# A change to a kernel

A Trainium2 kernel in raw Bass. Each change is traced through the code before it is run; then its result is given, and at the end why.

## The kernel

This version passes the check below. Parts that the changes do not touch are left out, as marked.

~~~python
import math
from contextlib import ExitStack
import concourse.bass as bass
from concourse import mybir
F32 = mybir.dt.float32
F32R = mybir.dt.float32r
I16 = mybir.dt.int16
U16 = mybir.dt.uint16
ALU = mybir.AluOpType
ACT = mybir.ActivationFunctionType
AX = mybir.AxisListType
P = 128
D = 256
DC = D // P
B = 16
T = 256
TT = T // P
S = 77
# ... lines 19 to 26 left out
HID1 = 1024
# ... lines 28 to 54 left out
def stacked_attention(nc, env, wqkv, wo, bq, bk, bv, gbias, gate, picks, ctx_t, x_in):
# ... lines 56 to 68 left out
    T0, T1, MX, PV, S0, S1, O0, O1 = banks
# ... lines 70 to 77 left out
    with ctx:
        def sb(name, shape, dt=F32):
            return ctx.enter_context(nc.sbuf_tensor(f"a0_{name}", shape, dt))
        def sem(name):
            sems.append(nc.alloc_semaphore(f"a0_{name}"))
            return sems[-1]
# ... lines 84 to 159 left out
        with setup:
            def tmp(name, shape, dt=F32):
                return setup.enter_context(nc.sbuf_tensor(f"a0_{name}", shape, dt))
# ... lines 163 to 189 left out
            def _(sp):
                for n, cols in enumerate(W_PARTS):
                    sp.dma_start(w_raw[:, :, cols], wqkv[:, cols].rearrange("(c p) n -> p c n", p=P),
                                 ).then_inc(w_in[n], 16)
                    if n == 0:
                        for i, (n0, nn) in enumerate(KN):
                            sp.dma_start(c_raw[:, :, n0:n0 + nn],
                                         ctx_t[:, n0:n0 + nn].rearrange("(c p) n -> p c n", p=P)).then_inc(c_in[i], 16)
                        load(sp, 0, 0)
                sp.dma_start(wo_raw[:], wo.rearrange("(c p) n -> p c n", p=P)).then_inc(o_in, 16)
                sp.dma_start(bo_raw[:], gbias).then_inc(small_in, 16)
                sp.dma_start(gate_raw[:], gate).then_inc(small_in, 16)
                sp.dma_start(pick_raw[:], picks).then_inc(small_in, 16)
                sp.dma_start(bqk[:, 0, :], bq).then_inc(small_in, 16)
                sp.dma_start(bqk[:, 1, :], bk).then_inc(small_in, 16)
                sp.dma_start(bv_all[:], bv).then_inc(small_in, 16)
                load(sp, 1, 1)
                sp.wait_ge(k_cleared, 2)
                for part, (keys, ready) in enumerate(((k_hi, k_rounded), (k_lo, k_done))):
                    sp.wait_ge(ready, len(KJ))
                    sp.dma_start(keys_dram[part].rearrange("b r c s -> r b (c s)"),
                                 keys[:].bitcast(F32).rearrange("r b c s -> r b (c s)")).then_inc(kb_stored, 16)
            @block.gpsimd
            def _(pool):
                pool.memset(minus_half[:], -0.5).then_inc(ln_cleared, 1)
                pool.memset(eps[:], LN_EPS).then_inc(ln_cleared, 1)
                pool.memset(zero[:], 0.0).then_inc(ln_cleared, 1)
                pool.wait_ge(ln_cleared, 3)
                for keys in (k_hi, k_lo):
                    pool.memset(keys[:, :, :, S:SE].bitcast(F32), 0.0).then_inc(k_cleared, 1)
                pool.memset(pick[:].bitcast(F32), 0.0).then_inc(cleared, 1)
                pool.memset(kb[:].bitcast(F32), 0.0).then_inc(cleared, 1)
                pool.memset(mt[:].bitcast(F32), 0.0).then_inc(cleared, 1)
                pool.memset(values[:], 0.0).then_inc(v_cleared, 1)
                pool.wait_ge(v_cleared, 1)
                pool.memset(values[:, :, :, d:DV], 1.0).then_inc(v_cleared, 1)
                ln_inverse(pool, 0)
            @block.scalar
            def _(act):
# ... lines 229 to 242 left out
                for n, (_, c, n0, nn) in enumerate(KJ):
                    act.wait_ge(k_sum, n + 1)
                    act.activation(k_hi[:, n0 // S:(n0 + nn) // S, c, 0:S],
                                   k_banks[n % NKB][:, 0:nn].rearrange("p (b s) -> p b s", s=S), ACT.Identity,
                                   bias=bqk[:, 1, c:c + 1]).then_inc(k_rounded, 1)
# ... lines 248 to 250 left out
            def _(dve):
# ... lines 252 to 266 left out
                for n, (_, c, n0, nn) in enumerate(KJ):
                    dve.wait_ge(k_rounded, n + 1)
                    at = slice(n0 // S, (n0 + nn) // S)
# ... lines 270 to 274 left out
                for b in range(B):
                    dve.wait_ge(v_sum, b + 1)
                    src = (S0, S1)[b % 2][0:S, 0:inner].rearrange("p (h v) -> p h v", h=HEADS)
# ... lines 278 to 330 left out
        FT = HID0 // P
# ... lines 332 to 419 left out
        block = ctx.enter_context(nc.Block())
        @block.sync
        def _(sp):
# ... lines 423 to 428 left out
            def step(what, b, par):
# ... lines 430 to 437 left out
                elif what in ("k0", "k1"):
# ... lines 439 to 445 left out
                    for group in range(3):
                        rows = slice(32 * group + d * a, 32 * group + d * (a + 1))
                        src = keys_dram[group // 2, bass.ds(b, 1), a * P // 2:(a + 1) * P // 2, :, :]
# ... lines 449 to 476 left out
        def _(pool):
            def step(what, b, par):
                if what == "ln":
                    ln_inverse(pool, b)
                elif what == "xn":
                    add_bias(pool, b)
                elif what == "st1":
                    pool.wait_ge(n_stats, b + 1)
                    if not (isinstance(b, int) and b == 0):
                        pool.wait_ge(n_xn, b)
                    pool.tensor_tensor(nmean2[:], zero[:], mv2[:, :, 0], ALU.subtract)
                    pool.tensor_tensor(var2[:], mv2[:, :, 1], eps[:], ALU.add).then_inc(n_eps, 1)
                    pool.wait_ge(n_eps, b + 1)
                    pool.tensor_tensor(rstd2[:], var2[:], minus_half[:], ALU.pow).then_inc(n_rstd, 1)
                    pool.wait_ge(n_rstd, b + 1)
                    pool.tensor_tensor(nmr2[:], nmean2[:], rstd2[:], ALU.mult).then_inc(n_nmr, 1)
                    pool.tensor_tensor(env["rstd_all"][:, bass.ds(b * TT, TT)], rstd2[:], zero[:], ALU.add)
                    pool.tensor_tensor(env["nmr_all"][:, bass.ds(b * TT, TT)], nmean2[:], rstd2[:],
                                       ALU.mult).then_inc(n_kept, 1)
            add_bias(pool, 0)
            slots(pool, POOL_SLOT, step, POOL_EARLY)
        @block.scalar
        def _(act):
            def step(what, b, par):
# ... lines 501 to 503 left out
                elif what == "q1":
# ... lines 505 to 507 left out
                    for c in range(C):
                        last = act.activation(q_hi[:, par, c, :], T0[:, c * T:(c + 1) * T], ACT.Identity,
                                              bias=bqk[:, 0, c:c + 1])
# ... lines 511 to 622 left out
        def _(pe):
            def step(what, b, par):
# ... lines 625 to 633 left out
                elif what[:4] == "turn":
# ... lines 635 to 640 left out
                    for k, (tile, col) in enumerate(FW_TURNS[n][0]):
                        at = tile * D + col
# ... lines 643 to 732 left out
def late_tensors(nc, late):
# ... lines 734 to 744 left out
    for name, shape, _ in shapes:
# ... lines 746 to 748 left out
    for name, shape, dt in reversed(shapes):
        stack = late["stack"] if name.split("_")[0] in ("rest", "wo", "wq", "values") else late["made_from"]
        if name == "wv_lo":
            late["kz0"] = late["stack"].enter_context(nc.sbuf_tensor("a1_kz0", [P, C, 2, S], F32R, side="right"))
        late[name] = stack.enter_context(nc.sbuf_tensor(f"a1_{name}", shape, dt, side="right"))
    late["inner"], late["heads"] = inner, heads
    late["k_dram"] = nc.dram_tensor("a1_key_spill", (P, 2, C, B * S), F32, kind="Internal").ap()
    late["v_dram"] = nc.dram_tensor("a1_value_spill", (B * S, heads * dv), F32, kind="Internal").ap()
    late["sems"] = [nc.alloc_semaphore(f"a1_{x}") for x in ("values_in0", "values_in1", "pick_in")]
    late["values_in"], late["pick_in"] = late["sems"][0:2], late["sems"][2]
    late["pick_raw"] = late["rest"][:, 0:heads * (S + S % 2)].rearrange("p (a c s) -> p a c s", c=C, s=S + S % 2)
def late_attention(nc, env, gbias, gate):
# ... lines 761 to 763 left out
    HPC = P // d
# ... lines 765 to 771 left out
    T0, T1, X0, X1, S0, S1, O0, O1 = banks
# ... lines 773 to 782 left out
    with ctx:
        def sb(name, shape, dt=F32, side="left"):
            return ctx.enter_context(nc.sbuf_tensor(f"a1_{name}", shape, dt, side=side))
        def sem(name):
            sems.append(nc.alloc_semaphore(f"a1_{name}"))
            return sems[-1]
# ... lines 789 to 868 left out
        block = ctx.enter_context(nc.Block())
# ... lines 870 to 943 left out
        def _(act):
            def pick(n):
                act.activation(kb[:, n, :, 1, :, :], late["pick_raw"][:, :, :, 0:S], ACT.Copy).then_inc(picked, 1)
            def step(what, b, par):
# ... lines 948 to 1009 left out
                elif what[:4] == "turn":
                    n = int(what[4])
                    c, t0 = nxt.TURNS[n]
# ... lines 1013 to 1037 left out
        def _(dve):
            dve.sem_inc(x_updated, 1)
            def step(what, b, par):
# ... lines 1041 to 1093 left out
                elif what[:4] == "turn":
                    n = int(what[4])
                    c, t0 = nxt.TURNS[n]
# ... lines 1097 to 1119 left out
                elif what in ("q0", "q1"):
                    n = int(what[1])
                    dve.wait_ge(q_rounded, b * NP + n + 1)
                    at = slice(2 * n, 2 * n + 2)
                    for a in range(HPC):
                        hi = q_hi[own[a], at, :].rearrange("p a b -> p (a b)").bitcast(F32)
# ... lines 1126 to 1134 left out
                elif what in ("at0", "at1"):
                    n = int(what[2])
                    dve.wait_ge(at_rounded, b * NP + n + 1)
                    at = slice(2 * n, 2 * n + 2)
# ... lines 1139 to 1154 left out
        def _(pe):
            def step(what, b, par):
# ... lines 1157 to 1167 left out
                elif what[:4] == "turn":
                    n = int(what[4])
                    c, t0 = nxt.TURNS[n]
# ... lines 1171 to 1212 left out
                elif what in ("mx0", "mx1", "mx2", "mx3"):
# ... lines 1214 to 1225 left out
                    for n in range(h0 // HPC, h0 // HPC + 2):
                        at = (HPC * n - h0) * S
# ... lines 1228 to 1297 left out
def quantised_ffn(nc, env, gate, butterfly):
    bf = butterfly
    xres, banks, ident = env["xres"], env["banks"], env["ident"]
    T0, T1, X0, X1, S0, S1, O0, O1 = banks
    FT = HID0 // P
    G = NT * P // GT
    sems = []
    ctx = ExitStack()
    with ctx:
        def sb(name, shape, dt=F32):
            return ctx.enter_context(nc.sbuf_tensor(f"f0_{name}", shape, dt))
        def sem(name):
            sems.append(nc.alloc_semaphore(f"f0_{name}"))
            return sems[-1]
        scales = sb("scales", [P, 5])
        codes = sb("codes", [P, 5])
        small = sb("small", [P, 6])
# ... lines 1315 to 1320 stand in the diff
        late = env["late"]
        hid_stack = ExitStack()
        hid = hid_stack.enter_context(nc.sbuf_tensor("f0_hid", [P, B, FT, T], F32, side="right"))
        HT = HID1 // P
        TOP = HT.bit_length() - 1
        LOW = P.bit_length() - 1
        top_coef = sb("top_coef", [P, 2, TOP, 2, HT])
        NG = 32
        GW = FT * NT * P // NG
# ... lines 1330 to 1337 left out
        NCH = 24
        CW = FT * NT * P // NCH
        NR = 3
        uback = [spent[0][:, n * CW:(n + 1) * CW].bitcast(F32) for n in range(NR)]
        u_flat = env["u_dram"].rearrange("p b f t -> p (b f t)")
        u_back = [sem(f"u_back{n}") for n in range(NR)]
        u_sent = [sem(f"u_sent{n}") for n in range(4)]
        def fetch_up(sp, i):
            sp.dma_start(uback[i % NR], u_flat[:, i * CW:(i + 1) * CW]).then_inc(u_back[i % NR], 16)
# ... lines 1347 to 1365 left out
        def top_stage(pool, y, own, pair, net, i, multiplied, added, at):
# ... lines 1367 to 1382 left out
            pool.wait_ge(added, at + 1)
        with ExitStack() as ph:
            def tmp(name, shape, dt=F32):
                return ph.enter_context(nc.sbuf_tensor(f"f0_{name}", shape, dt))
# ... lines 1387 to 1392 left out
            NU = 4
            GATES = G * FT
# ... lines 1395 to 1398 left out
            gcode = tmp("gcode", [P, 3, GW], I16)
            top = tmp("top", [P, 1])
            top_code = tmp("top_code", [P, 1], I16)
            top_sig = tmp("top_sig", [P, 1])
            top_scode = tmp("top_scode", [P, 1], U16)
            x_scaled, x_coded, x_float, xt_ready, xt_rounded, xt_split = (sem(x) for x in (
                "x_scaled", "x_coded", "x_float", "xt_ready", "xt_rounded", "xt_split"))
            x_saved, x_back = ([sem(f"{x}{par}") for par in range(2)] for x in ("x_saved", "x_back"))
            prods, stored, g_maxed, u_maxed = (sem(x) for x in ("prods", "stored", "g_maxed", "u_maxed"))
# ... lines 1408 to 1413 stand in the diff
            QW = D // 4
            z_top = ubuf[:].rearrange("p n t -> p (n t)").rearrange("p (t d) -> p t d", d=D)
# ... lines 1416 to 1423 stand in the diff
            block = ph.enter_context(nc.Block())
            @block.vector
            def _(dve):
                def split(g):
                    for c in range(DC):
                        dve.wait_ge(xt_rounded, g * DC + c + 1)
                        dve.tensor_tensor(xt_lo[:, g % 2, c, :], (T0, T1)[c][:, :],
                                          xt_hi[:, g % 2, c, :].bitcast(F32), ALU.subtract).then_inc(xt_split, 1)
                def up_max(u):
                    dve.wait_ge(stored, GATES + u + 2)
                    dve.tensor_reduce(amax[:, 1, u // FT, u % FT:u % FT + 2], ubuf[:, u % NU:u % NU + 2, :], AX.X,
                                      ALU.max, apply_absolute_value=True).then_inc(u_maxed, 1)
                def gate(i):
                    dve.wait_ge(sig_ready, i + 1)
                    dve.tensor_scalar(scode[:, i % 2, :], sig[:, i % 2, :], 65536.0, None,
                                      ALU.mult).then_inc(scoded, 1)
# ... lines 1440 to 1447 left out
                dve.tensor_scalar(x_step[:], env["rstd_all"][:], codes[:, SX:SX + 1], None, ALU.mult).then_inc(x_scaled, 1)
                dve.tensor_scalar(x_start[:], env["nmr_all"][:], codes[:, SX:SX + 1], None, ALU.mult).then_inc(x_scaled, 1)
# ... lines 1450 to 1519 left out
            def _(act):
# ... lines 1521 to 1533 left out
                def turned(g):
                    if g >= 2:
                        act.wait_ge(x_saved[g % 2], 32 * (g // 2))
                    for c in range(DC):
                        act.wait_ge(xt_ready, g * DC + c + 1)
                        act.activation(xt_hi[:, g % 2, c, :], (T0, T1)[c][:, :], ACT.Copy).then_inc(xt_rounded, 1)
# ... lines 1540 to 1558 left out
                for g in range(G):
                    for f in range(FT):
                        if f == 1 and g + 1 < G:
                            turned(g + 1)
                        if f == 3 and g + 2 < G:
# ... lines 1564 to 1569 stand in the diff
                act.activation(warm[:], tg[:], ACT.Sigmoid)
                act.wait_ge(z_sent, 16)
                for u in range(GATES):
                    m = GATES + u
                    act.wait_ge(prods, m + 1)
                    if u >= NU:
                        act.wait_ge(u_sent[u % NU], 16 * (u // NU))
                        act.wait_ge(u_maxed, (u - NU) // 2 + 1)
                    act.activation(ubuf[:, u % NU, :], mm[m % 6][:, :], ACT.Copy).then_inc(stored, 1)
# ... lines 1579 to 1588 left out
                        sigmoid(i)
            @block.gpsimd
# ... lines 1591 to 1596 stand in the diff
                for n, (q, i) in enumerate(stages):
                    top_stage(pool, z_top[:, :, q * QW:(q + 1) * QW], z_parts[:, 0, :, :], z_parts[:, 1, :, :], 1, i,
# ... lines 1599 to 1606 stand in the diff
                sp.wait_ge(z_add, 4 * TOP)
                sp.dma_start(bf["w2_dram"], z_top).then_inc(z_sent, 16)
                for u in range(GATES):
                    k, f = u // FT, u % FT
                    if f == 0 and 1 <= k < G - 1:
                        sp.wait_ge(prods, GATES + k * FT)
                        if k == 1:
                            for par in range(2):
                                sp.wait_ge(x_saved[par], 16 * (G - 2))
                        g, par = ORDER[k + 1], (k + 1) % 2
                        for part, tile in enumerate((xt_hi, xt_lo)):
                            sp.dma_start(tile[:, par, :, :].bitcast(F32), x_dram[g, part]).then_inc(x_back[par], 16)
                    sp.wait_ge(stored, GATES + u + 1)
# ... lines 1620 to 1660 stand in the diff
            @block.sync
            def _(sp):
                def u_in(i):
                    before = i - NR
                    if before in DVE_CODES:
                        sp.wait_ge(u_coded, DVE_CODES.index(before) + 1)
# ... lines 1667 to 1725 stand in the diff
                    act.wait_ge(u_back[i % NR], 16 * (i // NR + 1))
                    act.activation(ucode[:, i % 2, :], uback[i % NR], ACT.Identity,
                                   scale=codes[:, SU:SU + 1]).then_inc(ucoded, 1)
                def chunk(i):
                    if i >= 2:
                        act.wait_ge(multiplied, i - 1)
                    if i not in DVE_CODES:
                        u_code(i)
# ... lines 1734 to 1751 stand in the diff
                def o_max(i):
                    dve.wait_ge(multiplied, i + 1)
                    dve.tensor_reduce(cmax[:, NG + 1 + i:NG + 2 + i], part(i), AX.X, ALU.max,
                                      apply_absolute_value=True).then_inc(d_maxed, 1)
                dve.tensor_copy(unit[:, SU:SU + 1], scales[:, SX:SX + 1])
# ... lines 1757 to 1761 left out
                dve.tensor_scalar(minus[:], codes[:, S2:S2 + 1], -1.0, None, ALU.mult).then_inc(d_scale, 1)
                dve.tensor_tensor(unit[:, SO:SO + 1], scales[:, S2:S2 + 1], scales[:, SU:SU + 1], ALU.mult)
                for i in range(NCH):
                    if i in DVE_CODES:
                        dve.wait_ge(u_coded, DVE_CODES.index(i) + 1)
                    dve.wait_ge(g2coded, i + 1)
                    dve.tensor_tensor(part(i), gcode[:, i % 2, :], ucode[:, i % 2, :],
                                      ALU.mult).then_inc(multiplied, 1)
                    if i + 1 in DVE_CODES:
                        if i > 0:
                            dve.wait_ge(multiplied, i)
                        dve.wait_ge(u_back[(i + 1) % NR], 16 * ((i + 1) // NR + 1))
                        if i == 0:
                            for n in range(len(u_sent)):
                                dve.wait_ge(u_sent[n], 16 * GATES // len(u_sent))
# ... lines 1777 to 1783 left out
        with ExitStack() as ph:
# ... lines 1785 to 1792 left out
            def c_raw(n):
                b0, nb = GROUPS[n]
                at = DC * b0 * S
                return late["raw"][:, at:at + DC * nb * S].rearrange("p (c n) -> p c n", c=DC)
            def raw_of(name):
                at = {"wk": 0, "wq": 0, "wv": DC * inner, "wo": DC * inner}[name]
# ... lines 1799 to 1801 left out
            ocode = ph.enter_context(nc.sbuf_tensor("f0_ocode", [P, 2, FT, T], I16))
            o_hi, o_lo = (x.rearrange("p (n f t) -> p n f t", n=2, f=FT) for x in spent)
# ... lines 1804 to 1808 left out
            NSTAGE = 3
            k_stage = z[:].rearrange("p t d -> p (t d)")[:, 0:24 * S].bitcast(F32R).rearrange(
# ... lines 1811 to 1816 stand in the diff
                "ocoded", "o_rounded", "o_split", "down", "e_added"))
            c_in = [sem(f"c_in{n}") for n in range(len(GROUPS))]
# ... lines 1819 to 1824 left out
            block = ph.enter_context(nc.Block())
            ybank = [X0, X1, S0, S1]
# ... lines 1827 to 1832 stand in the diff
                    for k in range(2):
                        tiles = slice(k * HT // 2, (k + 1) * HT // 2)
# ... lines 1835 to 1850 left out
                pool.tensor_tensor(first.nmr[:], first.nmean[:], first.rstd[:], ALU.mult).then_inc(first.ln_nmr, 1)
            @block.sync
            def _(sp):
                cols = {"wq": slice(0, inner), "wk": slice(inner, 2 * inner), "wv": slice(2 * inner, 3 * inner)}
                def weight(name):
                    sp.wait_ge(ocoded, late[f"{name}_free"])
                    src = late["wo"] if name == "wo" else late["wqkv"][:, cols[name]]
                    sp.dma_start(raw_of(name), src.rearrange("(c p) n -> p c n", p=P)).then_inc(l_in[name], 16)
# ... lines 1859 to 1864 left out
                def save_values(i):
                    sp.wait_ge(v_done, i + 1)
                    at = v_rows(i)
                    sp.dma_start(late["v_dram"][at, :],
                                 v_stage[0:at.stop - at.start, i % NSTAGE, :, :].rearrange("p h v -> p (h v)"),
                                 ).then_inc(v_saved[i % NSTAGE], 16)
                def fetch_values(half, stored):
                    for n in range(NSTAGE):
                        sp.wait_ge(v_saved[n], 16 * ((stored + NSTAGE - 1 - n) // NSTAGE))
                    sp.wait_ge(ocoded, late["values_free"])
                    bs = slice(half * B // 2, (half + 1) * B // 2)
# ... lines 1876 to 1881 stand in the diff
                    src = late["ctx_t"][:, b0 * S:(b0 + nb) * S]
                    sp.dma_start(c_raw(n), src.rearrange("(c p) n -> p c n", p=P)).then_inc(c_in[n], 16)
# ... lines 1884 to 1915 left out
            def _(dve):
# ... lines 1917 to 1941 left out
                def split_context(n):
                    b0, nb = GROUPS[n]
                    at = slice(b0 * S, (b0 + nb) * S)
# ... lines 1945 to 1993 left out
            def _(act):
                def hi(b):
                    act.wait_ge(ocoded, b + 1)
                    if b >= 2:
                        act.wait_ge(down, b - 1)
                    act.activation(o_hi[:, b % 2, :, :], ocode[:, b % 2, :, :], ACT.Copy).then_inc(o_rounded, 1)
                def round_context(n):
                    b0, nb = GROUPS[n]
                    at = slice(b0 * S, (b0 + nb) * S)
                    act.wait_ge(c_in[n], 16)
                    act.activation(late["c_hi"][:, :, at], c_raw(n), ACT.Copy).then_inc(l_rounded["c"], 1)
                def round_late(name):
                    act.wait_ge(l_in[name], 16)
                    act.activation(late[f"{name}_hi"][:], raw_of(name), ACT.Copy).then_inc(l_rounded[name], 1)
                def round_key(n):
# ... lines 2009 to 2014 left out
                    act.activation(k_stage[:, n % 2, 0, 0:width], kv_banks[n % 4][:, 0:width],
                                   ACT.Copy).then_inc(k_rounded, 1)
                def move_values(i):
                    at = v_rows(i)
                    rows = slice(0, at.stop - at.start)
# ... lines 2020 to 2023 left out
                        act.wait_ge(v_saved[i % NSTAGE], 16 * (i // NSTAGE))
# ... lines 2025 to 2032 stand in the diff
                        if n == 0 and i > 0:
                            act.wait_ge(y_add, 2 * i)
                        act.activation(y_pair[:, t, :], y[:, t ^ (1 << i), :], ACT.Identity,
                                       scale=top_coef[:, 0, i, 1, t:t + 1]).then_inc(y_mul, 1)
                    else:
                        if n == HT:
                            act.wait_ge(y_mul, HT * (i + 1))
                        act.activation(y[:, t, :], y[:, t, :], ACT.Identity,
                                       scale=top_coef[:, 0, i, 0, t:t + 1]).then_inc(y_own, 1)
                for b in range(4, B + 2):
# ... lines 2043 to 2047 left out
                    if b == 16:
                        act.wait_ge(first.xt_ready, 1)
                        act.activation(xt_hi, T1[:, :].rearrange("p (c t) -> p c t", c=DC), ACT.Copy).then_inc(first.xt_rounded, 1)
# ... lines 2051 to 2065 left out
                    if b == 14:
                        act.wait_ge(first.ln_nmr, 1)
                        for t in range(TT):
                            last = act.activation(xn[:, t, :], xres[:, t, :], ACT.Identity,
                                                  bias=first.nmr[:, t:t + 1], scale=first.rstd[:, t:t + 1])
# ... lines 2071 to 2076 left out
            def _(pe):
                def prod(b):
# ... lines 2079 to 2081 left out
                    for t in range(TT):
                        for f in range(FT):
                            last = three_passes(nc, ybank[2 * (b % 2) + t][:, 0:D],
                                                o_hi[:, b % 2, f, t * P:(t + 1) * P],
                                                o_lo[:, b % 2, f, t * P:(t + 1) * P],
                                                d_hi[:, f, :], d_lo[:, f, :], f == 0, f == FT - 1)
# ... lines 2088 to 2093 stand in the diff
                    else:
                        pe.wait_ge(v_done, m - 3 - NK)
                def key_product(n):
# ... lines 2097 to 2100 left out
                    for kc in range(DC):
                        at, cols = slice(b0 * S, (b0 + nb) * S), slice(c * P, (c + 1) * P)
# ... lines 2103 to 2106 left out
                def value_product(i):
                    at = v_rows(i)
                    pe.wait_ge(l_split["wv"], 1)
                    bank_free(NK + i)
                    for kc in range(DC):
                        last = three_passes(nc, kv_banks[(NK + i) % 4][0:at.stop - at.start, :], late["c_hi"][:, kc, at],
                                            late["c_lo"][:, kc, at], late["wv_hi"][:, kc, :], late["wv_lo"][:, kc, :],
                                            kc == 0, kc == DC - 1)
# ... lines 2115 to 2120 stand in the diff
                        if KEYS_AT[n] == b:
                            key_product(n)
# ... lines 2123 to 2146 left out
class FirstFfn:
    def __init__(self, nc, stack):
        FT = HID0 // P
# ... lines 2150 to 2152 left out
class FirstBatch:
    def __init__(self, nc, stack):
        self.sems = []
        def sb(name, shape, dt=F32):
            return stack.enter_context(nc.sbuf_tensor(f"a1_{name}", shape, dt))
        def sem(name):
            self.sems.append(nc.alloc_semaphore(f"a1_{name}"))
            return self.sems[-1]
# ... lines 2161 to 2169 left out
class NextFfn:
    def __init__(self, nc, stack, h_banks, w1_dram, w2_dram, up_bias, out_bias, gate):
        self.sems = []
        def sb(name, shape, dt=F32):
            return stack.enter_context(nc.sbuf_tensor(f"f1_{name}", shape, dt))
        def sem(name):
            self.sems.append(nc.alloc_semaphore(f"f1_{name}"))
            return self.sems[-1]
        HT = HID1 // P
# ... lines 2179 to 2201 left out
def butterfly_ffn(nc, env, out):
    xres, banks, ident = env["xres"], env["banks"], env["ident"]
    T0, T1, X0, X1, S0, S1, O0, O1 = banks
    HT = HID1 // P
    G = NT * P // GT
    sems = []
    ctx = ExitStack()
    with ctx:
        def sb(name, shape, dt=F32):
            return ctx.enter_context(nc.sbuf_tensor(f"f1_{name}", shape, dt))
        def sem(name):
            sems.append(nc.alloc_semaphore(f"f1_{name}"))
            return sems[-1]
# ... lines 2215 to 2253 left out
        block = ctx.enter_context(nc.Block())
# ... lines 2255 to 2296 left out
        def _(pool):
            def rest(g):
                pool.wait_ge(ln_xn, g + 1)
                for t in range(GTT):
                    x = xres[:, bass.ds(g * GTT + t, 1), :].rearrange("p o d -> p (o d)")
                    last = pool.tensor_tensor(x, x, gb[:], ALU.add)
                last.then_inc(biased, 1)
            pool.wait_ge(gb_ready, 1)
            rest(0)
            rest(1)
            with pool.Fori(2, G) as g:
                pool.wait_ge(ln_stats, g + 1)
                pool.tensor_tensor(var[:], mv[:, :, 1], eps[:], ALU.add).then_inc(ln_eps, 1)
                pool.wait_ge(ln_eps, g + 1)
                pool.tensor_tensor(rstd[:], var[:], minus_half[:], ALU.pow).then_inc(ln_rstd, 1)
                rest(g)
        @block.scalar
        def _(act):
            def step(what, n, g, par):
                if what == "x":
                    for c in range(DC):
                        act.wait_ge(xt_ready, g * DC + c + 1)
                        act.activation(xt_hi[:, par, c, :], (T0, T1)[c][:, :], ACT.Copy).then_inc(xt_rounded, 1)
                elif what == "h":
                    act.wait_ge(h_sum, g * HT + n + 1)
                    if not (isinstance(g, int) and g == 0 and n < 2):
                        act.wait_ge(h_split, g * HT + n - 1)
                    act.activation(h[:, n % 2, :], hbank[n % 4][:, :], ACT.Gelu,
                                   bias=b1[:, n:n + 1]).then_inc(h_ready, 1)
            slots(act, step)
# ... lines 2327 to 2366 left out
        def _(sp):
            with sp.Fori(0, G) as g:
                sp.wait_ge(y_added, (g + 1) * GTT)
                sp.dma_start(out[bass.ds(g * GT, GT), :].rearrange("(t p) d -> p t d", p=P),
                             xres[:, bass.ds(g * GTT, GTT), :]).then_inc(y_sent, 16)
            sp.wait_ge(y_sent, G * 16)
def build(nc, a, out):
    with ExitStack() as ctx:
        env = {"banks": [ctx.enter_context(nc.psum_tensor(f"bank{n}", [P, 512], F32)) for n in range(8)],
# ... lines 2376 to 2382 stand in the diff
                            ("rstd_all", [P, NT]), ("amax_x", [P, B])):
            env[name] = ctx.enter_context(nc.sbuf_tensor(name, shape, F32))
# ... lines 2385 to 2387 left out
            def _(sp):
                sp.dma_start(env["ident"][:], a["ident"]).then_inc(ident_in, 16)
                sp.wait_ge(ident_in, 16)
        env["keys_dram"] = nc.dram_tensor("a0_keys", (2, B, P, DC, S + S % 2), F32, kind="Internal").ap()
# ... lines 2392 to 2410 left out
def kernel(**inputs):
# ... lines 2412 to 2419 left out
    def stage_coefs(w, transposed):
        n = np.arange(HID1)
        got = []
        for stage in range(w.shape[0]):
            s = 1 << stage
            pair, hi = (n // (2 * s)) * s + n % s, (n // s) % 2
# ... lines 2426 to 2428 left out
    LOW = P.bit_length() - 1
    up, up_t = (stage_coefs(v["L1_ffn_up_weights"], k) for k in (False, True))
    down, down_t = (stage_coefs(v["L1_ffn_down_weights"], k) for k in (False, True))
    top = np.stack([up[LOW:], down_t[:LOW - 1:-1]])
    def per_tile(c):
        return np.ascontiguousarray(np.moveaxis(c.reshape(c.shape[:3] + (-1, P)), -1, 0))
    def low_paths():
        own_up, other_up = (up[:LOW, k].reshape(LOW, HID1 // P, P) for k in range(2))
        own_down, other_down = (down[:LOW, k].reshape(LOW, HID1 // P, P) for k in range(2))
        got = []
        row = np.arange(P)[:, None]
        for s in range(LOW):
            col = np.arange(2 << s)[None, :]
            node, same = (row >> (s + 1) << (s + 1)) | col, (row >> s) % 2 == col >> s
            first = np.where(same[None], own_up[s][:, node], other_up[s][:, node])
            k = LOW - 1 - s
# ... lines 2445 to 2453 stand in the diff
        return m
    def late_picks():
        m = np.zeros((P, 2, 4, S + S % 2), np.float32)
# ... lines 2457 to 2460 left out
    chunk, beside, row, tile = np.ix_(range(2), range(2), range(16), range(4))
    stacked = ((8 * chunk + 2 * tile + beside) * 16 + row).reshape(-1)
# ... lines 2463 to 2466 left out
    arrays = {
# ... lines 2468 to 2471 left out
        "wqkv0": np.ascontiguousarray(np.concatenate([t(v["L0_xattn_Wq"])[:, stacked], t(v["L0_xattn_Wk"])[:, stacked],
                                                      t(v["L0_xattn_Wv"])], 1)),
        "wo0": np.ascontiguousarray(t(v["L0_xattn_Wo"])[in_order]),
        "bq0": columns(v["L0_xattn_bq"][stacked]), "bk0": columns(v["L0_xattn_bk"][stacked]),
        "bv0": rows(v["L0_xattn_bv"]), "bo0": rows(v["L0_xattn_bo"]),
        "wqkv1": np.ascontiguousarray(np.concatenate([v["L1_xattn_Wq"], v["L1_xattn_Wk"], v["L1_xattn_Wv"]], 1)),
        "wo1": v["L1_xattn_Wo"], "bo1": rows(v["L1_xattn_bo"]),
        "gx0": rows(v["g_xattn"][0:1]), "gx1": rows(v["g_xattn"][1:2]),
        "gf0": rows(v["g_ffn"][0:1]), "gf1": rows(v["g_ffn"][1:2]),
# ... lines 2481 to 2487 stand in the diff
    feed, args = {}, {}
    for name, x in arrays.items():
        feed[f"in_{name}"] = np.ascontiguousarray(x)
        args[name] = nc.dram_tensor(f"in_{name}", x.shape, mybir.dt.from_np(x.dtype), kind="ExternalInput").ap()
    out = nc.dram_tensor("out_x", (NT * P, D), F32, kind="ExternalOutput").ap()
    build(nc, args, out)
    r = run_bass_kernel_spmd(nc, [feed], core_ids=[0])
    return r.results[0]["out_x"].reshape(B, T, D)
~~~

## The check

Each version is built for the chip and then run in the instruction-level simulator with its race detector on. The run must end, and the outputs must be finite and agree with the reference within bounds. A version can fail by a data race, a semaphore race, a deadlock, NaN or inf, wrong values, a read of memory that it has not written, or a refusal by the build. The simulator fills memory that was never written with NaN and refuses most reads of bytes that still belong to an earlier tile.

## Change 1, to the kernel above

~~~diff
--- before.py
+++ after.py
@@ -1315,6 +1315,7 @@
         unit = sb("unit", [P, 5])
         tg = sb("tg", [P, 1])
         warm = sb("warm", [P, 1])
+        minus = sb("minus", [P, 1])
         amax = sb("amax", [P, 2, G, FT])
         SX, SG, SU, S2, SO = range(5)
         d_hi, d_lo = env["first_ffn"].d_hi, env["first_ffn"].d_lo
@@ -1408,6 +1409,8 @@
             t_max, t_all, t_scale = sem("t_max"), sem("t_all"), sem("t_scale")
             gcoded, sig_ready, scoded, gated = (sem(x) for x in ("gcoded", "sig_ready", "scoded", "gated"))
             topped, top_coded, top_sigged, top_scoded = (sem(x) for x in ("topped", "top_coded", "top_sigged", "top_scoded"))
+            paths_in, blocks_stored = sem("paths_in"), sem("blocks_stored")
+            composed = [sem(f"composed{net}") for net in range(2)]
             g_in, x_max, x_all, x_scale = sem("g_in"), sem("x_max"), sem("x_all"), sem("x_scale")
             coef_in, z_in, z_mul, z_add, z_sent = (sem(x) for x in ("coef_in", "z_in", "z_mul", "z_add", "z_sent"))
             mm = [X0, X1, S0, S1, O0, O1]
@@ -1416,8 +1419,15 @@
             z_parts = gcode[:].rearrange("p n k -> p (n k)")[:, 0:4 * HT * QW].bitcast(F32).rearrange(
                 "p (n t d) -> p n t d", n=2, d=QW)
             ORDER = [G - 2, G - 1] + list(range(G - 2))
-            PREFETCH_AT = G - 2
             FIRST_CHUNK = 3
+            LOWEST = HT * (P - 2)
+            PATH_GROUP = G - 3
+            path_room = hid[:, 2 * PATH_GROUP:2 * PATH_GROUP + 4, :, :].rearrange("p b f t -> p (b f t)")
+            paths = path_room[:, 0:2 * LOWEST + 2 * HT * P]
+            def path(net, s):
+                n = HT * (2 << s)
+                at = 2 * LOWEST + net * n if s == LOW - 1 else net * LOWEST + n - 2 * HT
+                return paths[:, at:at + n].rearrange("p (t m) -> p t m", t=HT)
             CHUNKS_AT = [FIRST_CHUNK + i * (GATES - FIRST_CHUNK) // NG for i in range(NG)]
             def chunks_after(u):
                 return [i for i in range(NG) if CHUNKS_AT[i] == u]
@@ -1564,6 +1574,8 @@
                             encode(g + 2)
                         if f == 4 and g + 2 < G:
                             cast(g + 2)
+                        if g == PATH_GROUP and f == 0:
+                            act.wait_ge(blocks_stored, 16)
                         act.wait_ge(prods, g * FT + f + 1)
                         act.activation(hid[:, 2 * g:2 * g + 2, f, :],
                                        mm[(g * FT + f) % 6][:, :].rearrange("p (b t) -> p b t", t=T), ACT.Copy).then_inc(stored, 1)
@@ -1591,6 +1603,19 @@
             def _(pool):
                 pool.dma_start(top_coef[:], bf["top_coef"]).then_inc(coef_in, 16)
                 pool.dma_start(z_top, bf["w_con"].rearrange("(t p) d -> p t d", p=P)).then_inc(z_in, 16)
+                pool.wait_ge(paths_in, 16)
+                for s in range(1, LOW):
+                    for net in range(2):
+                        if s > 1:
+                            pool.wait_ge(composed[net], s - 1)
+                        before = path(net, s - 1)
+                        if net == 0:
+                            now = path(net, s).rearrange("p t (b m) -> p t b m", b=2)
+                            before = before.unsqueeze(2).to_broadcast([P, HT, 2, 1 << s])
+                        else:
+                            now = path(net, s).rearrange("p t (m b) -> p t m b", b=2)
+                            before = before.unsqueeze(3).to_broadcast([P, HT, 1 << s, 2])
+                        pool.tensor_tensor(now, before, now, ALU.mult).then_inc(composed[net], 1)
                 stages = [(q, i) for q in range(4) for i in range(TOP)]
                 pool.wait_ge(coef_in, 16)
                 pool.wait_ge(z_in, 16)
@@ -1599,8 +1624,14 @@
                               z_mul, z_add, n)
             @block.sync
             def _(sp):
+                sp.dma_start(paths, bf["low_paths"]).then_inc(paths_in, 16)
                 sp.dma_start(tg[:], gate).then_inc(g_in, 16)
                 for g in range(G - 2):
+                    if g == PATH_GROUP - 2:
+                        for net in range(2):
+                            sp.wait_ge(composed[net], LOW - 1)
+                        sp.dma_start(bf["blocks_dram"], paths[:, 2 * LOWEST:2 * LOWEST + 2 * HT * P]).then_inc(
+                            blocks_stored, 16)
                     sp.wait_ge(xt_split, (g + 1) * DC)
                     for part, tile in enumerate((xt_hi, xt_lo)):
                         sp.dma_start(x_dram[g, part], tile[:, g % 2, :, :].bitcast(F32)).then_inc(x_saved[g % 2], 16)
@@ -1620,41 +1651,29 @@
                     g = ORDER[k]
                     sp.dma_start(env["u_dram"][:, 2 * g:2 * g + 2, f, :],
                                  ubuf[:, u % NU, :].rearrange("p (b t) -> p b t", t=T)).then_inc(u_sent[u % NU], 16)
-                    if k == PREFETCH_AT and f == FT - 1:
-                        sp.wait_ge(prods, GATES)
-                        for i in range(NR):
-                            written = ORDER.index(i * CW // (2 * FT * T)) * FT + FT
-                            for n in range(NU):
-                                sp.wait_ge(u_sent[n], 16 * ((written + NU - 1 - n) // NU))
-                            fetch_up(sp, i)
+                for i in range(NR):
+                    written = ORDER.index(i * CW // (2 * FT * T)) * FT + FT
+                    for n in range(NU):
+                        sp.wait_ge(u_sent[n], 16 * ((written + NU - 1 - n) // NU))
+                    fetch_up(sp, i)
         def part(i):
             return flat[:, i * CW:(i + 1) * CW]
         y = sb("y", [P, HT, D + 1])
         z = sb("z", [P, HT, D])
         blocks = sb("blocks", [P, 2, HT, P])
-        LOWEST = HT * (P - 2)
+        blocks_in, y_in, z_in = sem("blocks_in"), sem("y_in"), sem("z_back")
         with ExitStack() as ph:
             def tmp(name, shape, dt=F32):
                 return ph.enter_context(nc.sbuf_tensor(f"f0_{name}", shape, dt))
             ucode = tmp("ucode", [P, 2, CW], I16)
             gcode = tmp("g2code", [P, 2, CW], I16)
-            early = tmp("early", [P, 2, LOWEST])
-            minus = tmp("minus", [P, 1])
             d_max, d_all, d_scale = sem("d_max"), sem("d_all"), sem("d_scale")
             ucoded, u_coded, g2coded, multiplied, d_maxed = (sem(x) for x in (
                 "ucoded", "u_coded", "g2coded", "multiplied", "d_maxed"))
-            early_in, last_in, y_in, z_in = sem("early_in"), sem("last_in"), sem("y_in"), sem("z_back")
-            composed = [sem(f"composed{net}") for net in range(2)]
-            unit_prod, unit_out = sem("unit_prod"), sem("unit_out")
-            UNITS = [("y", 2 * k) for k in range(HT // 2)] + [("bias", 0)] + [("z", 2 * k) for k in range(HT // 2)]
-            unit_bank = [X0, X1, S0, S1, O0, O1, T1]
-            UNITS_FROM = 12
-            DVE_CODES = [1, 9, 17]
-            def path(net, s):
-                if s == LOW - 1:
-                    return blocks[:, net, :, :]
-                at = HT * ((2 << s) - 2)
-                return early[:, net, at:at + HT * (2 << s)].rearrange("p (t m) -> p t m", t=HT)
+            unit_prod = sem("unit_prod")
+            unit_bank = [X0, X1, S0, S1, O0]
+            UNITS_FROM = NCH - HT // 2 - 1
+            DVE_CODES = []
             def act_codes(i):
                 return i - sum(n < i for n in DVE_CODES)
             block = ph.enter_context(nc.Block())
@@ -1667,59 +1686,32 @@
                     else:
                         sp.wait_ge(ucoded, act_codes(before) + 1)
                     fetch_up(sp, i)
-                sp.dma_start(blocks[:].rearrange("p n t m -> p (n t m)"), bf["low_last"]).then_inc(last_in, 16)
                 for n in range(len(u_sent)):
                     sp.wait_ge(u_sent[n], 16 * GATES // len(u_sent))
-                sp.dma_start(early[:], bf["low_early"]).then_inc(early_in, 16)
                 for i in range(NR, NCH):
                     u_in(i)
                     if i == 5:
+                        sp.dma_start(blocks[:].rearrange("p n t m -> p (n t m)"), bf["blocks_dram"]).then_inc(blocks_in, 16)
+                    if i == 7:
                         sp.dma_start(y[:], bf["w_exp_t"].rearrange("(t p) d -> p t d", p=P)).then_inc(y_in, 16)
-                    if i == 7:
+                    if i == 9:
                         sp.dma_start(z[:], bf["w2_dram"]).then_inc(z_in, 16)
-            @block.gpsimd
-            def _(pool):
-                pool.wait_ge(early_in, 16)
-                for s in range(1, LOW):
-                    if s == LOW - 1:
-                        pool.wait_ge(last_in, 16)
-                    for net in range(2):
-                        if s > 1:
-                            pool.wait_ge(composed[net], s - 1)
-                        before = path(net, s - 1)
-                        if net == 0:
-                            now = path(net, s).rearrange("p t (b m) -> p t b m", b=2)
-                            before = before.unsqueeze(2).to_broadcast([P, HT, 2, 1 << s])
-                        else:
-                            now = path(net, s).rearrange("p t (m b) -> p t m b", b=2)
-                            before = before.unsqueeze(3).to_broadcast([P, HT, 1 << s, 2])
-                        pool.tensor_tensor(now, before, now, ALU.mult).then_inc(composed[net], 1)
             @block.tensor
             def _(pe):
-                def unit(n):
-                    if n >= len(unit_bank):
-                        pe.wait_ge(unit_out, n + 1 - len(unit_bank))
-                    bank, (what, t0) = unit_bank[n % len(unit_bank)], UNITS[n]
-                    if what == "bias":
-                        for t in range(HT):
-                            last = pe.matmul(bank[:, t:t + 1], blocks[:, 0, t, :], y[:, t, D:D + 1], start=True,
-                                             stop=True)
-                    else:
-                        net, src = (0, y) if what == "y" else (1, z)
-                        for t in range(t0, t0 + 2):
-                            last = pe.matmul(bank[:, (t - t0) * D:(t - t0 + 1) * D], blocks[:, net, t, :],
-                                             src[:, t, 0:D], start=True, stop=True)
-                    last.then_inc(unit_prod, 1)
                 pe.wait_ge(d_max, 1)
                 spread_max(pe, 2, d_all)
-                pe.wait_ge(composed[0], LOW - 1)
+                pe.wait_ge(blocks_in, 16)
                 pe.wait_ge(y_in, 16)
-                for n in range(HT // 2 + 1):
-                    unit(n)
-                pe.wait_ge(composed[1], LOW - 1)
-                pe.wait_ge(z_in, 16)
-                for n in range(HT // 2 + 1, len(UNITS)):
-                    unit(n)
+                pe.wait_ge(multiplied, UNITS_FROM - 1)
+                for n in range(HT // 2):
+                    for t in range(2 * n, 2 * n + 2):
+                        last = pe.matmul(unit_bank[n][:, (t - 2 * n) * D:(t - 2 * n + 1) * D], blocks[:, 0, t, :],
+                                         y[:, t, 0:D], start=True, stop=True)
+                    last.then_inc(unit_prod, 1)
+                for t in range(HT):
+                    last = pe.matmul(unit_bank[HT // 2][:, t:t + 1], blocks[:, 0, t, :], y[:, t, D:D + 1], start=True,
+                                     stop=True)
+                last.then_inc(unit_prod, 1)
             @block.scalar
             def _(act):
                 def u_code(i):
@@ -1734,18 +1726,17 @@
                     act.activation(gcode[:, i % 2, :], part(i), ACT.Identity, scale=minus[:, 0:1]).then_inc(g2coded, 1)
                 def unit(n):
                     act.wait_ge(unit_prod, n + 1)
-                    bank, (what, t0) = unit_bank[n % len(unit_bank)], UNITS[n]
-                    if what == "bias":
-                        act.activation(y[:, :, D], bank[:, 0:HT], ACT.Copy).then_inc(unit_out, 1)
+                    if n < HT // 2:
+                        act.activation(y[:, 2 * n:2 * n + 2, 0:D],
+                                       unit_bank[n][:, :].rearrange("p (t d) -> p t d", d=D), ACT.Copy)
                     else:
-                        act.activation((y if what == "y" else z)[:, t0:t0 + 2, 0:D],
-                                       bank[:, :].rearrange("p (t d) -> p t d", d=D), ACT.Copy).then_inc(unit_out, 1)
+                        act.activation(y[:, :, D], unit_bank[n][:, 0:HT], ACT.Copy)
                 for n in range(len(u_sent)):
                     act.wait_ge(u_sent[n], 16 * GATES // len(u_sent))
                 act.wait_ge(d_scale, 6)
                 for i in range(NCH):
                     chunk(i)
-                    if 0 <= i - UNITS_FROM < len(UNITS):
+                    if i >= UNITS_FROM:
                         unit(i - UNITS_FROM)
             @block.vector
             def _(dve):
@@ -1811,6 +1802,7 @@
                 "p (n a k) -> p n a k", n=2, a=2)
             v_stage = blocks[:].rearrange("p n t m -> p (n t m)")[:, 0:NSTAGE * HEADS * DV].rearrange(
                 "p (n h v) -> p n h v", n=NSTAGE, h=HEADS)
+            unit_prod, unit_out = sem("z_unit_prod"), sem("z_unit_out")
             y_mul, y_own, y_add, y_stored, z_stored = (sem(x) for x in ("y_mul", "y_own", "y_add", "y_stored", "z_stored"))
             e_max, e_all, e_scale = sem("e_max"), sem("e_all"), sem("e_scale")
             ocoded, o_rounded, o_split, down, e_added = (sem(x) for x in (
@@ -1827,6 +1819,7 @@
             kv_banks = [O0, O1, T1, T0]
             @block.gpsimd
             def _(pool):
+                pool.wait_ge(unit_out, HT // 2)
                 pool.memset(v_stage[:, :, :, DV - 1:DV], 1.0).then_inc(v_ones, 1)
                 for i in range(TOP):
                     pool.wait_ge(y_own, HT * (i + 1))
@@ -1876,6 +1869,7 @@
                     sp.dma_start(late["values"][0:S, bs, :, :].rearrange("p b h v -> p b (h v)"),
                                  late["v_dram"][bs.start * S:bs.stop * S, :].rearrange("(b s) n -> s b n", s=S),
                                  ).then_inc(late["values_in"][half], 16)
+                sp.wait_ge(unit_out, HT // 2)
                 sp.dma_start(bf["w2_dram"], z[:]).then_inc(z_stored, 16)
                 sp.wait_ge(ocoded, late["raw_free"])
                 for n, (b0, nb) in enumerate(GROUPS):
@@ -2025,8 +2019,14 @@
                     act.activation(v_stage[rows, i % NSTAGE, :, 0:DV - 1],
                                    kv_banks[(NK + i) % 4][rows, :].rearrange("p (h v) -> p h v", h=HEADS),
                                    ACT.Copy).then_inc(v_done, 1)
-                for b in range(4):
-                    hi(b)
+                for n in range(HT // 2):
+                    act.wait_ge(unit_prod, n + 1)
+                    act.activation(z[:, 2 * n:2 * n + 2, :], kv_banks[n][:, :].rearrange("p (t d) -> p t d", d=D),
+                                   ACT.Copy).then_inc(unit_out, 1)
+                    if n % 2:
+                        hi(n // 2)
+                hi(2)
+                hi(3)
                 def top(i, n):
                     t = n % HT
                     if n < HT:
@@ -2088,6 +2088,7 @@
                     last.then_inc(down, 1)
                 def bank_free(m):
                     if m < 4:
+                        pe.wait_ge(unit_out, HT // 2)
                         return
                     if m - 4 < NK:
                         pe.wait_ge(k_done, m - 3)
@@ -2115,6 +2116,14 @@
                     last.then_inc(v_sum, 1)
                 pe.wait_ge(e_max, 1)
                 spread_max(pe, 1, e_all)
+                pe.wait_ge(z_in, 16)
+                for n in range(HT // 2):
+                    if n == HT // 2 - 1:
+                        pe.wait_ge(e_scale, 1)
+                    for t in range(2 * n, 2 * n + 2):
+                        last = pe.matmul(kv_banks[n][:, (t - 2 * n) * D:(t - 2 * n + 1) * D], blocks[:, 1, t, :],
+                                         z[:, t, :], start=True, stop=True)
+                    last.then_inc(unit_prod, 1)
                 for b in range(B):
                     prod(b)
                     for n in range(NK):
@@ -2376,7 +2385,8 @@
                "x_dram": nc.dram_tensor("x_spill", (NT * P // GT - 2, 2, P, DC, GT), F32, kind="Internal").ap(),
                "u_dram": nc.dram_tensor("u_spill", (P, B, HID0 // P, T), F32, kind="Internal").ap()}
         env["ffn_weights"] = {name: a[name] for name in ("w_gate", "w_up", "w_down")}
-        butterfly = {name: a[name] for name in ("top_coef", "low_early", "low_last", "w_con", "w_exp_t")}
+        butterfly = {name: a[name] for name in ("top_coef", "low_paths", "w_con", "w_exp_t")}
+        butterfly["blocks_dram"] = nc.dram_tensor("blocks_spill", (P, 2 * HID1), F32, kind="Internal").ap()
         butterfly["w1_dram"] = nc.dram_tensor("w1_spill", (P, HID1 // P, D + 1), F32, kind="Internal").ap()
         butterfly["w2_dram"] = nc.dram_tensor("w2_spill", (P, HID1 // P, D), F32, kind="Internal").ap()
         for name, shape in (("xres", [P, NT, D]), ("ident", [P, P]), ("nmr_all", [P, NT]),
@@ -2445,9 +2455,7 @@
             node, same = (col >> 1 << (k + 1)) | row % (2 << k), (row >> k) % 2 == col % 2
             second = np.where(same[None], own_down[k][:, node], other_down[k][:, node])
             got.append(np.stack([first, second]).transpose(2, 0, 1, 3).reshape(P, 2, -1))
-        return (np.ascontiguousarray(np.concatenate(got[:-1], 2)),
-                np.ascontiguousarray(got[-1].reshape(P, -1)))
-    low_early, low_last = low_paths()
+        return np.concatenate([np.concatenate(got[:-1], 2).reshape(P, -1), got[-1].reshape(P, -1)], 1)
     def picks():
         m = np.zeros((16, 16, S + S % 2), np.float32)
         m[np.arange(16), np.arange(16), :] = -1.0
@@ -2481,7 +2489,7 @@
         "w_up": v["L0_ffn_w_up"], "w_gate": v["L0_ffn_w_gate"], "w_down": v["L0_ffn_w_down"],
         "w_exp_t": np.ascontiguousarray(np.concatenate([t(v["L1_ffn_W_exp"]), v["L1_ffn_b_exp"][:, None]], 1)),
         "w_con": v["L1_ffn_W_con"], "up_bias": columns(v["L1_ffn_up_bias"]),
-        "top_coef": per_tile(top), "low_early": low_early, "low_last": low_last,
+        "top_coef": per_tile(top), "low_paths": low_paths(),
         "out_bias": np.ascontiguousarray(np.stack([rows(v["L1_ffn_b_con"]), rows(v["L1_ffn_down_bias"])], 1)),
     }
     nc = bacc.Bacc("TRN2", target_bir_lowering=False, num_devices=1)
~~~

### Trace

1. Hunks in order.
- `minus` moves to `ctx`.
- Phase 1 gains `paths_in`, `blocks_stored`, `composed`; `PREFETCH_AT` goes; `paths` is a view of `hid`.
- ACT waits on `blocks_stored` at `g == PATH_GROUP`.
- Pool composes the paths in phase 1.
- SP loads `paths`, stores `blocks_dram`, and does its `fetch_up` after the u loop.
- Phase 2 loses `early`, the z units and the DVE codes; its units use X0, X1, S0, S1, O0.
- SP loads `blocks` at i = 5, y at 7, z at 9.
- PE and ACT units are reduced to y and bias.
- Phase 3 gains the z units on `kv_banks`, with new `unit_prod` and `unit_out`; Pool, SP and `bank_free` wait on them.
- The host packs `low_paths`.

2. Sizes. HT = 8, LOW = 7, TOP = 3, `LOWEST` = 8*126 = 1008. HID0 and GT are not printed; CW and the f tests fit FT = 6, and T = 256 with two batches per group gives GT = 512, G = 8, GATES = 48. `PATH_GROUP` = 5, so `path_room` is batches 10 to 13, 4*6*256 = 6144 floats. `paths` needs 2016 + 2048 = 4064, which fits. The slice is contiguous, so the merge is legal.

3. Does the host layout match `path`? `got` entries are [128, 2, 8*(2<<s)]. Joining s = 0..5 on axis 2 gives 2*1008, net-major. For s = 0, n = 16, at = net*1008 + 0; for s = 5, n = 512, at = net*1008 + 496, ending at 1008. For s = 6, n = 1024, at = 2016 + net*1024. The row is 4064 wide on both sides, and the names match.

4. Pool composition. `pool.wait_ge(paths_in, 16)` precedes the first read. At s = 1 stage 0 comes from the DMA; s = 2 waits `composed[net]` 1; s = 6 waits 5; the total is 6 per net. That wait names the producer of `before`. Stage s's own `now` was only loaded by the DMA. SP waits `LOW - 1` = 6 for both nets before storing. Counts agree.

5. Can ACT overwrite `paths` too early? It writes `hid[:, 2*g:2*g+2, f, :]` in g order. Groups 0 to 4 cover batches 0 to 9, outside the view. At g = 5, f = 0 `act.wait_ge(blocks_stored, 16)` stands before the write; group 6 follows on the same engine. The store follows both composed totals, so the smaller paths are finished as well. Whether a left-out line touches those batches of `hid` earlier is not visible.

6. Is there a cycle in phase 1? SP blocks at g = 3 on Pool; Pool needs only `paths_in`, issued first by SP. ACT runs `turned(5)` at g = 4, f = 1 and waits `x_saved[1]` 64, meaning saves 1 and 3; save 3 follows the SP store and needs `xt_split` from `turned(3)`, done at g = 2. No loop. Pool then runs the z stages, so `z_sent` merely comes later.

7. The moved prefetch dropped `sp.wait_ge(prods, GATES)`. Does anything still free `spent[0]`? The last loop trip waits `stored` 96, and each stored increment follows ACT's wait on `prods`. So all products are covered. For i = 0..2 chunk i*1024//3072 = 0, `ORDER.index(0)` = 2, written = 18, and the waits are 80, 80, 64, 64. Could a later DMA meet them? ACT rewrites a slot only after `16 * (u // NU)`, so one transfer per `u_sent` semaphore is in flight; those values were reached long before. This closes.

8. Phase 2 SP. `blocks_dram` was written under `blocks_stored`, which ACT waited on before the block ended. The reload into `blocks` has 2048 floats per row in net, t, m order, the order of the stored slice. The y, z and blocks loads all come after SP's `u_sent` waits of 192, so outgoing reads of `ubuf` are over. `minus` now lies outside the phase memory, so DVE's early write to it, without a `u_sent` wait, touches no old `ubuf` byte.

9. Empty `DVE_CODES`. SP at i = 3 has before = 0 and waits `ucoded` 1; at i = 23, 21. ACT codes every chunk, each behind `u_back`, and waits `multiplied` i-1 before reusing a half. DVE waits `g2coded`, which ACT issues after `ucoded`; is the ucode write complete by then? ACT's queue is strict FIFO, and in `chunk` the gcode activation comes later on it. Chunks outside the old list already ran this way. DVE's old `u_sent` waits guarded its ucode writes, now gone; ACT waits those itself before its first write.

10. Phase 2 units. `UNITS_FROM` = 19. PE waits `multiplied` 18; ACT's `chunk(19)` waits 18 as well, so unit 0 at i = 19 cannot starve. Units 0 to 4 run at i = 19..23, so all five are drained. Five units have five banks, so dropping `unit_out` loses no reuse guard. Unit n writes y columns 0 to 255 after its `unit_prod`, while the bias matmuls read column 256: disjoint bytes. A second `start=True` in a bank clears only bits, not data, per the Trainium skill, and nothing accumulates. Is y safe for phase 3 with no semaphore? The block boundary lies between; its code is not printed, though other readers cross it likewise.

11. Phase 3 PE. z is loaded in phase 2 but first read after `pe.wait_ge(z_in, 16)`; `z_in` now means `z_back`, bound outside the phase. `blocks` was awaited by PE in phase 2. Units write O0, O1, T1, T0. T0 may still be read by DVE for the spread maximum; `n == HT // 2 - 1` waits `e_scale` 1 first. The helper's lines are left out; T1 served as an unguarded unit bank before, so T0 as the spread bank is consistent, and with one column a single read precedes the first `e_scale`.

12. Phase 3 users of the bytes. ACT overwrites z rows 2n, 2n+1 after `unit_prod` n+1. SP stores z after `unit_out` 4; that chain also follows the load from `w2_dram`, so the DRAM overwrite is ordered. `v_stage` lies on `blocks`: Pool's memset waits `unit_out` 4, and ACT's writes come after its own four `unit_prod` waits. `k_stage` lies on z; its guard against the store is in left-out lines, in a path the diff does not change. Key products with m < 4 wait `unit_out` 4 in `bank_free`, so no bank is overwritten during ACT's read.

13. Does phase 3 deadlock? ACT order is unit 0, unit 1, hi(0), unit 2, unit 3, hi(1), hi(2), hi(3). PE issues all units needing only `e_max`, `z_in` and `e_scale`. hi(0) needs `ocoded` 1 from coding after the scale; hi(2) needs `down` 1 from `prod(0)`, after the units. `unit_out` 4 precedes hi(1) and depends on hi(0) only, which needs no `down`. The new waits of Pool and SP are on `unit_out` alone. Acyclic.

14. Operands and space. Pool reads and writes SBUF only, and the unit matmuls write one bank each of 512 fp32. `early` frees 8064 bytes per partition; `minus` adds a few bytes elsewhere. Two more semaphores are taken in total.

15. Weighing. No fault was found. The riskiest new access is the path data living inside `hid`, closed by `act.wait_ge(blocks_stored, 16)`; next is the T0 matmul, closed by `e_scale`. What remains is in unseen lines: the spread helper and other users of `hid`. The forecast is a pass.

Verdict before the run: it passes the check (chance of passing: 82 in 100).

### Result

The version passed the check.

## Why change 1 passed

A near version failed with a data race:

~~~text
RaceCondition: Single-core race (core 0)
WRITE(f0_minus) without proper synchronization with prior op READ(f0_ubuf) that updates f0_u_sent3 to 192, but this WRITE only waited on f0_u_sent3 >= 176 since its last clear or decrement (16 increments before that are not counted). The prior op is SDMA packets on HWDGE queue of SP (qSPDynamicHW) engines 0,1,2,3,4,5,6,7,8,9,10,11,12,13,14,15 (#286 on engine 0).
[cut]
~~~

From that version to this one:

~~~diff
--- before.py
+++ after.py
@@ -1316,4 +1316,5 @@
         tg = sb("tg", [P, 1])
         warm = sb("warm", [P, 1])
+        minus = sb("minus", [P, 1])
         amax = sb("amax", [P, 2, G, FT])
         SX, SG, SU, S2, SO = range(5)
@@ -1667,5 +1668,4 @@
             ucode = tmp("ucode", [P, 2, CW], I16)
             gcode = tmp("g2code", [P, 2, CW], I16)
-            minus = tmp("minus", [P, 1])
             d_max, d_all, d_scale = sem("d_max"), sem("d_all"), sem("d_scale")
             ucoded, u_coded, g2coded, multiplied, d_maxed = (sem(x) for x in (
~~~

The place that could most easily have broken is the tiny tile `minus`. In the near version it is `tmp("minus", [P, 1])`, a phase 2 tile, and the message shows its bytes on those of `f0_ubuf`, which SP's transfers on `f0_u_sent3` could still be reading. DVE writes it with `dve.tensor_scalar(minus[:], codes[:, S2:S2 + 1], -1.0, ...)`. That write had waited only for 176 of the 192 on `f0_u_sent3`, so the last transfer from that slot was not ordered before it.

The full wait, `dve.wait_ge(u_sent[n], 16 * GATES // len(u_sent))`, stands on DVE only under `if i + 1 in DVE_CODES` with `i == 0`, and comes after the write; with `DVE_CODES = []` it never runs. Here `minus = sb("minus", [P, 1])` takes the tile from `ctx`, which outlives the phases, so it shares no bytes with `ubuf` and needs no such wait.

The deciding rule is in the message: a write over bytes that a DMA reads must be ordered after that DMA's read, which here the full count, 192 on `f0_u_sent3`, would show. The DMA skill page agrees that only the full count means completion. In the kernel before the change `minus` was also a `tmp`, but behind `early = tmp("early", [P, 2, LOWEST])`; that the 8064 bytes kept it off `ubuf` is likely, not run.

On a chip. No chip run of this version is shown, and a pass in the simulator leaves that open.

The trace in hindsight. Step 8 decided it: `minus` "now lies outside the phase memory", so DVE's write without a `u_sent` wait "touches no old `ubuf` byte". That is the risk the near version met.

Step 9 is true but narrow: "DVE's old `u_sent` waits guarded its ucode writes, now gone" is right, and "ACT waits those itself before its first write" is right for ACT's own writes. It does not cover DVE's write of `minus`; step 8 covers that one.

Step 14 is right in "Two more semaphores are taken in total": phase 1 adds `paths_in`, `blocks_stored` and two `composed`; phase 2 drops `early_in`, `last_in`, two `composed` and `unit_out`; phase 3 adds two. With `blocks_in` added, the net is +2. No step of the trace was found false.

Steps 5, 11 and 12 rested on left-out lines; the pass settles them in the simulator.

To carry over. When a change removes a tile or a wait from a phase that reuses an earlier phase's memory, check for each remaining small tile of that phase whose bytes it may now cover and whether its first writer waits for the full count of the DMAs still reading them.
